# A change to a kernel

A Trainium2 kernel in raw Bass. Each change is traced through the code before it is run; then its result is given, and at the end why.

## The inputs

From the reference program:

~~~python
kernel_name = 'mk_gnn_resnorm_d2_gnn_r8_4a3870'
~~~

The reference program's inputs, by name, type and shape:

~~~text
x: float32 [12500, 64]
src: int32 [200000]
dst: int32 [200000]
edge_attr_32: float32 [200000, 32]
edge_type_8: int32 [200000]
L0_gnn_u: float32 [16, 32]
L0_gnn_W1: float32 [192, 64]
L0_gnn_b1: float32 [64]
L0_gnn_W2: float32 [160, 64]
L0_gnn_b2: float32 [64]
L1_gnn_fc_weight: float32 [8, 64, 64]
L1_gnn_attn_weight: float32 [8, 128, 1]
~~~

## The kernel

This version passes the check below. Parts that the changes do not touch are left out, as marked.

~~~python
import concourse.bass as bass
from concourse import mybir
from contextlib import ExitStack
import collections
F32 = mybir.dt.float32
BF16 = mybir.dt.bfloat16
I32 = mybir.dt.int32
ALU = mybir.AluOpType
ACT = mybir.ActivationFunctionType
AXX = mybir.AxisListType.X
P = 128
N = 12500
D = 64
DE = 32
R = 8
E = 200000
NB = -(-N // P)
NP = NB * P
NT = -(-E // P)
O = 8
# ... lines 21 to 23 left out
SO = -(-(NT + NB - 1) // (4 * O)) * 4
NS = SO * O
# ... lines 26 to 37 left out
assert NS >= NT + NB - 1 and NS % P == 0 and TO % Q == 0 and SO % Q == 0 and SO % G == 0
# ... lines 39 to 46 left out
def bank(ctx, nc, name, shape, dtype=F32):
    t = ctx.enter_context(nc.psum_tensor(name, [P, 512 if dtype is F32 else 1024], dtype))
# ... lines 49 to 80 left out
def phase_inputs(nc, A):
    with ExitStack() as ctx:
        sem = lambda n: ctx.enter_context(nc.semaphore(n))
        sb = lambda n, s, d: ctx.enter_context(nc.sbuf_tensor(n, s, d))
# ... lines 85 to 88 left out
        fct = A.rhs1[:, 0:R * D].rearrange("i (r c) -> i r c", c=D)
# ... lines 90 to 95 left out
        PART = [(0, 4), (4, QC)]
        pB = [[bank(ctx, nc, f"p_b{k}{h}", [P, b - a, 2 * D]) for h, (a, b) in enumerate(PART)] for k in range(2)]
# ... lines 98 to 103 left out
        block = ctx.enter_context(nc.Block())
# ... lines 105 to 107 left out
        def _(e):
# ... lines 109 to 126 left out
        def _(e):
# ... lines 128 to 147 left out
        def _(e):
# ... lines 149 to 163 left out
            for i, (q0, q1) in enumerate(CHUNKS):
                e.wait_ge(s_pb, i + 1)
                e.copy(pairs[:, q0:q0 + PART[0][1], :], pB[i % 2][0]).then_inc(s_be, 1)
        @block.tensor
        def _(e):
            e.wait_ge(s_wb, 32)
            for i, (q0, q1) in enumerate(CHUNKS):
# ... lines 171 to 174 left out
                for h, (a, b) in enumerate(PART):
                    for q in range(a, b):
                        last = e.matmul(pB[i % 2][h][:, q - a, :], xTB[:, q0 + q, :], A.W1b2[:, :], start=True, stop=True)
# ... lines 178 to 185 left out
        def _(e):
            done = Chain(e, s_v)
            def moved(i):
                q0, q1 = CHUNKS[i]
                e.wait_ge(s_pb, i + 1)
                e.tensor_copy(pairs[:, q0 + PART[1][0]:q1, :], pB[i % 2][1]).then_inc(s_bo, 1)
# ... lines 192 to 207 left out
            e.tensor_reduce(out=cnt[:, :], in_=gt[:, :, :].rearrange("p c k -> p (c k)"), axis=AXX, op=ALU.add).then_inc(s_cnt, 1)
# ... lines 209 to 229 left out
def phase_order(nc, A):
    with ExitStack() as ctx:
        sem = lambda n: ctx.enter_context(nc.semaphore(n))
        sb = lambda n, s, d: ctx.enter_context(nc.sbuf_tensor(n, s, d))
# ... lines 234 to 256 left out
        block = ctx.enter_context(nc.Block())
        flat = lambda a: a.rearrange("(c z) -> c z", z=1)
        @block.sync
        def _(e):
# ... lines 261 to 289 left out
        def _(e):
            bad = descends(e, A, "or_pool")
            with e.If(bad > 0):
# ... lines 293 to 296 left out
                with e.Fori(0, NTP) as t:
                    take(e, s_pos)
                    for k, (col, to, at) in enumerate(((0, flat(A.dst_s), posi), (1, A.srcT_s.rearrange("p (t z) -> (p t) z", z=1), posT),
# ... lines 300 to 302 left out
                        e.indirect_dma_start(out=to, in_=src, in_offset=None,
                                             out_offset=bass.IndirectOffsetOnAxis(ap=at[:, 0:1], axis=0)).then_inc(s_sc[k], 16)
        @block.vector
        def _(e):
            done = Chain(e, s_v)
            bad = descends(e, A, "or_dve")
            with e.If(bad > 0):
# ... lines 310 to 323 left out
                with e.Fori(0, NTP) as t:
# ... lines 325 to 328 left out
                    done(e.tensor_reduce(out=pos[:, :], in_=at[:, :], axis=AXX, op=ALU.add))
# ... lines 330 to 340 left out
        def _(e):
# ... lines 342 to 354 left out
        def _(e):
# ... lines 356 to 360 left out
def weave(*streams):
    streams = list(streams)
    while streams:
        for g in list(streams):
            if next(g, streams) is streams:
                streams.remove(g)
# ... lines 367 to 374 left out
def gathers(e, A, ring, table, idx, s_g, landed, used, summed, ping=None, echo=None, first=NT, free={}):
# ... lines 376 to 379 left out
    for t in range(NT):
# ... lines 381 to 385 left out
        if s >= RT and j in (2, 4, 6):
            e.wait_ge(summed, O * (s - RT + BEHIND - 1) + j)
        if j % 4 == 1 and t > first:
            e.wait_ge(echo, ECHO * ((t - first) // 4 + 1))
        e.indirect_dma_start(out=ring[:, place(t), :], out_offset=None, in_=table[:, :],
                             in_offset=bass.IndirectOffsetOnAxis(ap=idx[:, t:t + 1], axis=0)).then_inc(s_g[s % len(s_g)], 16)
# ... lines 392 to 401 left out
def phase_layer0(nc, A):
# ... lines 403 to 405 left out
    with ExitStack() as ctx:
        sem = lambda n: ctx.enter_context(nc.semaphore(n))
        sb = lambda n, s, d: ctx.enter_context(nc.sbuf_tensor(n, s, d))
        pb = lambda n, s: bank(ctx, nc, n, s)
        ring = sb("ring0", [P, RING, D], F32)
        OH = sb("oh0", [P, QO, O, P], F32)
        OHT = sb("oht0", [P, 2, O, P], BF16)
# ... lines 413 to 426 left out
        pM = ctx.enter_context(nc.psum_tensor("p0_m", [P, 4, 512], F32))
# ... lines 428 to 431 left out
        pT = pb("p0_t", [P, O, D])
        pS = [pb(f"p0_s{h}", [P, O, D]) for h in range(2)]
        pI = ctx.enter_context(nc.psum_tensor("p0_i", [P, 512], F32))
# ... lines 435 to 446 left out
        S = {n: sem("l0_" + n) for n in names}
# ... lines 448 to 453 left out
        block = ctx.enter_context(nc.Block())
        @block.sync
        def _(e):
# ... lines 457 to 475 left out
        def _(e):
            gathers(e, A, ring, A.Btab, idx, s_g, S["landed"], S["full"], S["acc"], S["ping"], S["echo"], EARLY, {XT0 // O: (T["a"], len(CHUNKS))})
        @block.scalar
        def _(e):
# ... lines 480 to 533 left out
            def relus(of):
                for s in range(QE):
                    attributes(s, of)
                for s in range(SO):
# ... lines 538 to 540 left out
                    if s % G == 0 and s + G < SO:
                        rows_loaded(e, A, drow, s_dr, S["oht"], s // G + 1)
                    if s and s + QE - 1 < SO:
# ... lines 544 to 552 left out
        def _(e):
# ... lines 554 to 622 left out
            for s in range(SO + 1):
                if s < SO:
                    e.reg_load(breg, A.brow[0:1, s * O:(s + 1) * O])
                    e.wait_ge(S["oht"], s + 1)
                    for j in range(O):
# ... lines 628 to 630 left out
                        e.matmul(parts(j), OHT[:, s % 2, j, :], A.A3[:, bass.ds(b, 1), :].rearrange("p a c -> p (a c)"),
# ... lines 632 to 646 left out
        def _(e):
# ... lines 648 to 653 left out
            def remainder(i):
# ... lines 655 to 658 left out
                for h in range(2):
                    ins = e.tensor_tensor(out=rA[:, i % 2, :, h, :], in0=pA[i % 2][h], in1=A3v[:, q0:q1, h, 0:D], op=ALU.subtract)
# ... lines 661 to 719 left out
            e.scalar_tensor_tensor(out=A.typT, in0=idx[:, :], scalar=float(R), in1=A.typT, op0=ALU.mult, op1=ALU.add).then_inc(T["ix"], 1)
# ... lines 721 to 734 left out
            def onehots(s):
                if s >= QO:
                    e.wait_ge(S["s"], s - QO + 1)
                e.tensor_tensor(out=OH[:, s % QO, :, :], in0=iota.unsqueeze(1).to_broadcast([P, O, P]),
                                in1=A.dstl[:, s * O:(s + 1) * O].unsqueeze(2).to_broadcast([P, O, P]),
                                op=ALU.is_equal)
                e.wait_ge(s_dr[s // G % 2], 16 * (s // G // 2 + 1))
                e.tensor_scalar(out=OHT[:, s % 2, :, :], in0=drow[:, s // G % 2, s % G, :, :], scalar1=A.kcol[:, 0:1], scalar2=None,
                                op0=ALU.is_equal).then_inc(S["oht"], 1)
            def summed(s, j):
                if s == 0 and j == 0:
                    e.wait_ge(T["zero"], 1)
                if j == 0:
                    e.wait_ge(S["s"], s + 1)
                if s or j:
                    e.wait_ge(S["acc"], s * O + j)
                b = e.snap(breg[j], min_val=0, max_val=NB)
                acc = A.acc0[:, bass.ds(b, 1), :]
                e.tensor_tensor(out=acc, in0=acc, in1=pS[s % 2][:, j:j + 1, :], op=ALU.add).then_inc(S["acc"], 1)
# ... lines 754 to 759 left out
            def added(s, j):
# ... lines 761 to 763 left out
                ins = e.tensor_tensor(out=pT[:, j:j + 1, :], in0=pT[:, j:j + 1, :], in1=full[:, bass.ds(t, 1), :], op=ALU.add)
# ... lines 765 to 767 left out
            onehots(0)
            for s in range(SO + 2):
                if s + 1 < SO:
                    onehots(s + 1)
                if s < SO:
                    if s:
                        e.wait_ge(S["msg"], s)
                    for h in range(2):
                        e.wait_ge(S[f"m{h}"], s + 1)
                        e.tensor_reduce(out=pT[:, h * H:(h + 1) * H, :], in_=half(h), axis=AXX, op=ALU.add).then_inc(T["dve"], 1)
                if s >= 2:
                    e.reg_load(breg, A.brow[0:1, (s - 2) * O:(s - 1) * O])
                if s < SO:
# ... lines 781 to 785 left out
                for j in range(O):
                    if s >= 2:
                        summed(s - 2, j)
                    if s < SO:
                        added(s, j)
def phase_mid(nc, A):
# ... lines 792 to 795 left out
    with ExitStack() as ctx:
        sem = lambda n: ctx.enter_context(nc.semaphore(n))
        sb = lambda n, s, d: ctx.enter_context(nc.sbuf_tensor(n, s, d))
# ... lines 799 to 805 left out
        Zst = sb("Z_stage", [P, ZR, 2, R, ZW], F32)
        Sst = sb("S_stage", [P, 2, QC, 2, 2 * R], F32)
        Spt = sb("S_parts", [P, 2, LNB, R, 4], BF16)
        b2 = sb("b2", [P, D], F32)
        brf = sb("block_row", [1, NS + 1], F32)
        awb = sb("aw_bcast", [P, R, 2 * D], F32)
        prod = sb("fc_aw", [P, 2, R, D], F32)
        rhsS = sb("rhs_s", [P, 4 * R], F32)
        fct = A.rhs1[:, 0:R * D].rearrange("i (r c) -> i r c", c=D)
# ... lines 815 to 819 left out
        turned = lambda k, n: pt[k % 2][:, 0:n * P].rearrange("p (q k) -> p q k", k=P)
        QS = [(0, 4), (4, QC)]
        pS = lambda k: pt[k][:, 3 * P:3 * P + (QS[k][1] - QS[k][0]) * 4 * R].rearrange("p (q c) -> p q c", c=4 * R)
        s_b2, s_pt, s_tc, s_w, s_o1, s_ln, s_sub, s_sq, s_var, s_root, s_x1 = (sem("mid_" + n) for n in (
            "b2 turned copied w2 o1 ln sub sq var root x1").split())
# ... lines 825 to 828 left out
        block = ctx.enter_context(nc.Block())
        Zv = A.Ztab.rearrange("(b p r) c -> p b (r c)", p=P, r=R)
# ... lines 831 to 836 left out
        use = {u: n for n, u in enumerate(USES)}
        @block.tensor
        def _(e):
            e.matmul(pz[0][0][:, 0:D], A.ones[0:1, :], A.b2row[0:1, :], start=True, stop=True).then_inc(s_b2, 1)
            def transposed(what, i, steps=(0, 1, 2)):
                n = use[what, i]
                for k in steps:
# ... lines 844 to 852 left out
                    for q in range(q0, q1):
                        b = i * LNB + 2 * q
                        src = (A.acc0 if what == "agg" else A.x1)[:, b:b + 2, :].rearrange("p b d -> p (b d)")
                        last = e.transpose(turned((3 * n + k) % 2, 3)[:, q - q0, :], src, A.ident[:, :])
# ... lines 857 to 870 left out
            def scores(i):
                e.wait_ge(s_tc, 3 * use["x1", i] + 3)
                if i == 0:
                    e.wait_ge(s_b2, 7)
                for k, (q0, q1) in enumerate(QS):
                    for q in range(q0, q1):
                        last = e.matmul(pS(k)[:, q - q0, :], x1T[:, i % 2, q, :], rhsS[:, :], start=True, stop=True)
                last.then_inc(s_ps, 1)
            def projected(i, q):
# ... lines 880 to 887 left out
                for h in range(2):
                    r = slice(h * D, (h + 1) * D)
                    last = e.matmul(pz[n % 2][h], x1T[r, i % 2, q, :], A.rhs1[r, 0:R * D], start=True, stop=True)
# ... lines 891 to 898 left out
            for i in range(NC):
                for q in range(QC):
                    projected(i, q)
                    if i == 0 and q == 1:
                        scores(0)
# ... lines 904 to 909 left out
                    if q == 5 and i + 1 < NC:
                        scores(i + 1)
        @block.scalar
        def _(e):
            e.dma_start(awb[:, :, :], A.aw_in.rearrange("r c z -> (r c z)").partition_broadcast(P)
                        .rearrange("p (r c) -> p r c", r=R)).then_inc(A.s_typ, 16)
# ... lines 916 to 918 left out
            def copied(what, i, steps=(0, 1, 2)):
# ... lines 920 to 926 left out
                for k in steps:
                    q0, q1 = T3[k]
                    e.wait_ge(s_pt, 3 * n + k + 1)
                    e.copy(to[:, i % 2, q0:q1, :], turned((3 * n + k) % 2, q1 - q0)).then_inc(s_tc, 1)
# ... lines 931 to 972 left out
        def _(e):
# ... lines 974 to 979 left out
            for half in range(2):
                e.wait_ge(s_b2, 5)
                for h in range(2):
                    r = slice(h * D, (h + 1) * D)
                    ins = e.tensor_reduce(out=rhsS[r, (2 * h + half) * R:(2 * h + half + 1) * R], in_=prod[r, half, :, :], axis=AXX, op=ALU.add)
# ... lines 985 to 988 left out
            def step(ins):
                nonlocal count
                count += 1
                ins.then_inc(s_ln, 1)
                return count
            def nodes(i):
# ... lines 995 to 999 left out
                for h in range(2):
                    ins = e.tensor_tensor(out=y.rearrange("p (q h) d -> p q h d", h=2)[:, :, h, :], in0=pw(i, h),
# ... lines 1002 to 1005 left out
                k = step(e.scalar_tensor_tensor(out=y, in0=y, scalar=0.0, in1=A.x1[:, blocks(i), :], op0=ALU.max, op1=ALU.add))
                yield
                e.wait_ge(s_ln, k)
                k = step(e.tensor_reduce(out=m, in_=y, axis=AXX, op=ALU.add))
# ... lines 1010 to 1016 left out
                else:
                    e.wait_ge(s_root, 1)
                e.tensor_reduce(out=v, in_=SQ[:, i % 2, :, :], axis=AXX, op=ALU.add).then_inc(s_var, 1)
                yield
                e.wait_ge(s_root, i + 2)
                k = step(e.reciprocal(out=v, in_=v))
                yield
                e.wait_ge(s_ln, k)
                e.tensor_tensor(out=A.x1[:, blocks(i), :], in0=y, in1=over(v), op=ALU.mult).then_inc(s_x1, 1)
            first, second = nodes(0), nodes(1)
            for k in (0, 0, 0, 0, 0, 0, 0, 1, 1, 1, 1, 1, 1, 1):
                next((first, second)[k], None)
            for i in range(NC):
                ahead = nodes(i + 2) if i + 2 < NC else iter(())
                for q in range(QC):
                    n = i * QC + q
                    e.wait_ge(s_z, n + 1)
                    if n >= ZR:
                        e.wait_ge(s_zd[n % ZR], 16 * (n // ZR))
                    e.tensor_copy(Zst[:, n % ZR, 0, :, 0:D], rel(pz[n % 2][0])).then_inc(s_zv, 1)
                    if q != 4:
                        next(ahead, None)
                    if q == QC - 1:
                        next(ahead, None)
                    if n == 2 * QC - 1:
                        e.wait_ge(s_cont, 1)
                        e.tensor_tensor(out=same[:, :], in0=brf[:, 1:NS + 1], in1=brf[:, 0:NS], op=ALU.is_equal).then_inc(s_cont, 1)
        @block.gpsimd
        def _(e):
            done = Chain(e, s_v)
            done(e.memset(Zst[:, :, :, :, D:D + 1], 1.0))
            done(e.memset(Spt[:, :, :, :, 3:4], 0.0))
            done(e.memset(A.S23[:, NB:NB + 1, :], 0.0))
            done(e.memset(brf[:, 0:1], -1.0))
            e.tensor_copy(brf[:, 1:NS + 1], A.brow[0:1, :]).then_inc(s_cont, 1)
            for i in range(NC):
                S = Sst[:, i % 2, :, :, :].rearrange("p q h c -> p (q h) c")
                src, dst = S[:, :, 0:R].unsqueeze(3), S[:, :, R:2 * R]
                ps = lambda k: Spt[:, i % 2, :, :, k:k + 1]
                pd = lambda k: A.S23[:, blocks(i), k * R:(k + 1) * R]
                e.wait_ge(s_se, i + 1)
                if i >= 2:
                    e.wait_ge(s_zp, QC * (i - 1))
                e.tensor_copy(ps(0), src)
                done(e.tensor_copy(pd(0), dst))
                e.tensor_tensor(out=src, in0=src, in1=ps(0), op=ALU.subtract)
                done(e.tensor_tensor(out=dst, in0=dst, in1=pd(0), op=ALU.subtract))
                e.tensor_copy(ps(1), src)
                done(e.tensor_copy(pd(1), dst))
                e.tensor_tensor(out=ps(2), in0=src, in1=ps(1), op=ALU.subtract)
                done(e.tensor_tensor(out=pd(2), in0=dst, in1=pd(1), op=ALU.subtract))
                e.sem_inc(s_pp, 1)
                for q in range(QC):
                    n = i * QC + q
                    if n >= ZR:
                        e.wait_ge(s_zd[n % ZR], 16 * (n // ZR))
                    e.tensor_copy(Zst[:, n % ZR, :, :, D + 1:D + 3],
                                  Spt[:, i % 2, 2 * q:2 * q + 2, :, :].bitcast(F32)).then_inc(s_zp, 1)
        @block.sync
        def _(e):
            for i, (q0, q1) in enumerate(CHUNKS):
                if i % 2 == 0:
                    e.dma_start(xT[:, q0:q1, :], A.xTA_in[:, q0:q1, :]).then_inc(A.s_xc[i], 16)
            for n in range(NQ):
                if n == QC:
                    e.dma_start(A.idx1[:, :], A.ix1_d).then_inc(s_ix, 16)
                    e.dma_start(A.typ1[:, :], A.typ_d).then_inc(s_ix, 16)
                    e.dma_start(A.trow[0:1, :, :].rearrange("a (c s) w -> a c (s w)", c=SC), A.rows_d[:, P:2 * P].unsqueeze(0)).then_inc(s_ix, 16)
                if n == 3 * QC:
                    e.wait_ge(s_cont, 2)
                    e.dma_start(A.cont_d.rearrange("(a k) -> a k", a=1), same[:, :]).then_inc(A.s_x, 16)
                if n == 4 * QC:
                    e.wait_ge(A.s_x, 32)
                    e.dma_start(A.cont1[:, :], A.cont_d.partition_broadcast(P)).then_inc(s_ix, 16)
                e.wait_ge(s_zv, n + 1)
                e.wait_ge(s_za, n + 1)
                e.wait_ge(s_zp, n + 1)
                e.dma_start(Zv[:, 2 * n:2 * n + 2, :], Zst[:, n % ZR, :, :, :].rearrange("p b r c -> p b (r c)")).then_inc(s_zd[n % ZR], 16)
            for k in range(ZR):
                e.wait_ge(s_zd[k], 16 * len(range(k, NQ, ZR)))
# ... lines 1097 to 1102 stand in the diff
        pb = lambda n, s: bank(ctx, nc, n, s)
        ring = sb("ring1", [P, RING, ZW], F32)
        ring_s = ring[:, :, :].bitcast(BF16)
        OH = sb("oh1", [P, QO, O, P], BF16)
        OHT = sb("oht1", [P, QT, O, P], BF16)
        drow = sb("drow1", [P, 2, G, O, P], BF16)
        OHe = sb("ohe", [P, 2, O, P], F32)
        OHx = sb("ohx", [P, 2, O, P], F32)
        idx, typ, cont = A.idx1, A.typ1, A.cont1
        trow, xrow = A.trow, A.xrow
        TY = sb("ty", [P, 3, O, R], BF16)
        pr = sb("prod", [P, O, 3 * R], F32)
        ev = sb("ev", [P, QV, O], F32)
        ms = sb("mslot", [P, O], F32)
        mr = sb("mrun", [P, QV * O + 1], F32)
        m3 = sb("m3", [P, 2, O, 3], BF16)
        rem = sb("mrem", [P, O], F32)
        fd = sb("fd", [P, QV, O], F32)
        ff = sb("ff", [P, QV, O], F32)
        md = sb("md", [P, O], F32)
# ... lines 1123 to 1133 stand in the diff
        s_dr = [sem(f"l1_dr{q}") for q in range(2)]
        s_io = sem("l1_io")
        block = ctx.enter_context(nc.Block())
        @block.sync
        def _(e):
            for g in range(SO // G):
                rows_loaded(e, A, drow, s_dr, S["oht"], g)
        @block.gpsimd
        def _(e):
            gathers(e, A, ring, A.Ztab, idx, s_g, S["landed"], S["s"], S["acc"])
        @block.scalar
        def _(e):
            def weights(s):
                r, o = s % QV, s % 2
                e.wait_ge(S["ed"], s + 1)
                e.activation(ex[:, o, :], ed[:, o, :], ACT.Exp).then_inc(S["ex"], 1)
                e.activation(ff[:, r, :], fd[:, r, :], ACT.Exp)
                e.wait_ge(S["ex"], s + 1)
                for j in range(O):
                    ins = e.activation(OHx[:, o, j, :], OH[:, s % QO, j, :], ACT.Copy, scale=ex[:, o, j:j + 1])
                ins.then_inc(S["ohx"], 1)
            def scored(s):
                e.wait_ge(S["ev"], s + 1)
                for j in range(O):
# ... lines 1158 to 1166 stand in the diff
            breg = [e.alloc_register(f"l1pb{j}") for j in range(O)]
            treg = [e.alloc_register(f"l1pt{j}") for j in range(O)]
            ureg = [e.alloc_register(f"l1pu{j}") for j in range(O)]
            xreg = e.alloc_register("l1px")
            landed = e.alloc_register("l1pn")
            def scores(s):
                e.reg_load(breg, A.brow[0:1, s * O:(s + 1) * O])
                e.reg_load(treg, trow[0:1, s, :])
                e.reg_load(xreg, xrow[0:1, s, 0:1])
                e.reg_alu(landed, xreg, 0, ALU.max)
                e.wait_ge(S["oht"], s + 1)
                if s:
                    e.wait_ge(S["ev"], s)
                for j in range(O):
                    b = e.snap(breg[j], min_val=0, max_val=NB)
                    e.matmul(pE[:, j, :], OHT[:, s % QT, j, :], A.S23[:, bass.ds(b, 1), :], start=True, stop=False)
                    if j == 0:
                        e.wait_ge(S["landed"], e.snap(landed, min_val=1, max_val=TO))
                    t = e.snap(treg[j], min_val=0, max_val=RING - 1)
                    part = ring_s[:, bass.ds(t, 1), 2 * D + 2:2 * D + 5].rearrange("p a i -> p (a i)")
                    last = e.matmul(pE[:, j, :], A.ident_h[:, :], part.unsqueeze(2).to_broadcast([P, 3, R]), start=False, stop=True)
                last.then_inc(S["e"], 1)
            def turned(s):
                e.wait_ge(S["ohe"], s + 1)
                for j in range(O):
                    last = e.transpose(pX[:, j, :], OHe[:, s % 2, j, :], A.ident[:, :])
                last.then_inc(S["x"], 1)
# ... lines 1194 to 1200 stand in the diff
                    e.reg_load(ureg, trow[0:1, s, :])
                    e.wait_ge(S["ohx"], s + 1)
                for j in range(4 * h, 4 * h + 4):
                    t = e.snap(ureg[j], min_val=0, max_val=RING - 1)
# ... lines 1205 to 1221 stand in the diff
            breg = [e.alloc_register(f"l1vb{j}") for j in range(O)]
            e.tensor_copy(iota, A.iota[:, 0:P]).then_inc(s_io, 1)
            done(e.memset(mr[:, :], 0.0))
            done(e.memset(A.acc1[:, :, :], 0.0))
            count = collections.Counter()
            def step(ins):
                count["dve"] += 1
                ins.then_inc(S["ty"], 1)
            def stepped():
                e.wait_ge(S["ty"], count["dve"])
            def onehots(s):
                e.tensor_tensor(out=OH[:, s % QO, :, :], in0=iota.unsqueeze(1).to_broadcast([P, O, P]),
                                in1=A.dstl[:, s * O:(s + 1) * O].unsqueeze(2).to_broadcast([P, O, P]), op=ALU.is_equal)
                e.tensor_tensor(out=TY[:, s % 3, :, :], in0=iota[:, 0:R].unsqueeze(1).to_broadcast([P, O, R]),
                                in1=typ[:, s * O:(s + 1) * O].unsqueeze(2).to_broadcast([P, O, R]), op=ALU.is_equal)
                e.wait_ge(s_dr[s // G % 2], 16 * (s // G // 2 + 1))
                e.tensor_scalar(out=OHT[:, s % QT, :, :], in0=drow[:, s // G % 2, s % G, :, :], scalar1=A.kcol[:, 0:1], scalar2=None,
                                op0=ALU.is_equal).then_inc(S["oht"], 1)
            def scores(s):
                e.wait_ge(S["e"], s + 1)
                e.wait_ge(S["oht"], s + 1)
                step(e.tensor_tensor(out=pr[:, :, :].rearrange("p s (a r) -> p s a r", r=R),
                                     in0=pE.rearrange("p s (a r) -> p s a r", r=R),
                                     in1=TY[:, s % 3, :, :].unsqueeze(2).to_broadcast([P, O, 3, R]), op=ALU.mult))
                stepped()
                e.tensor_reduce(out=ev[:, s % QV, :], in_=pr[:, :, :], axis=AXX, op=ALU.add).then_inc(S["ev"], 1)
            def maxima(s):
                r = s % QV
                run, last = mr[:, r * O + 1:(r + 1) * O + 1], mr[:, r * O:(r + 1) * O]
                now = cont[:, s * O:(s + 1) * O]
                part = lambda i: m3[:, s % 2, :, i:i + 1]
                if r == 0:
                    step(e.tensor_copy(mr[:, 0:1], mr[:, QV * O:QV * O + 1]))
                e.wait_ge(S["x"], s + 1)
                step(e.tensor_reduce(out=ms[:, :], in_=pX[:, :, :], axis=AXX, op=ALU.max))
                yield
                stepped()
                step(e.tensor_tensor_scan(out=run, data0=now, data1=ms[:, :], initial=mr[:, r * O:r * O + 1], op0=ALU.mult, op1=ALU.max))
                yield
                stepped()
                step(e.tensor_copy(part(0), run.unsqueeze(2)))
                step(e.tensor_tensor(out=fd[:, r, :], in0=last, in1=now, op=ALU.mult))
                yield
                stepped()
                step(e.tensor_tensor(out=rem[:, :].unsqueeze(2), in0=run.unsqueeze(2), in1=part(0), op=ALU.subtract))
                step(e.tensor_tensor(out=fd[:, r, :], in0=fd[:, r, :], in1=run, op=ALU.subtract))
                yield
                stepped()
                step(e.tensor_copy(part(1), rem[:, :].unsqueeze(2)))
                yield
                stepped()
                e.tensor_tensor(out=part(2), in0=rem[:, :].unsqueeze(2), in1=part(1), op=ALU.subtract).then_inc(S["m3"], 1)
            def sums(s):
                e.reg_load(breg, A.brow[0:1, s * O:(s + 1) * O])
                for j in range(O):
                    if j == 0:
                        e.wait_ge(S["s0"], s + 1)
                    elif j == 4:
                        e.wait_ge(S["s"], s + 1)
                    if s or j:
                        e.wait_ge(S["acc"], s * O + j)
                    b = e.snap(breg[j], min_val=0, max_val=NB)
                    acc = A.acc1[:, bass.ds(b, 1), :]
                    e.scalar_tensor_tensor(out=acc, in0=acc, scalar=ff[:, s % QV, j:j + 1], in1=pS[s % 2][j // 4][:, j % 4:j % 4 + 1, :],
                                           op0=ALU.mult, op1=ALU.add).then_inc(S["acc"], 1)
# ... lines 1287 to 1307 stand in the diff
    with ExitStack() as ctx:
        sem = lambda n: ctx.enter_context(nc.semaphore(n))
        sb = lambda n, s, d: ctx.enter_context(nc.sbuf_tensor(n, s, d))
        Y = sb("Yo", [P, NB, D], F32)
        SQ = sb("SQo", [P, 2, LNB, D], F32)
        den = sb("den", [P, NB, 1], F32)
        mean = bank(ctx, nc, "po_mean", [P, CH, LNB])
        rstd = bank(ctx, nc, "po_rstd", [P, CH, LNB])
        var = sb("var_o", [P, CH, LNB], F32)
        s_raw, s_y, s_mean, s_sub, s_sq, s_var, s_root, s_rs, s_out, s_oa, s_od = (sem("out_" + n) for n in (
            "raw y mean sub sq var root rstd out out_act dma").split())
        HV = 8
        block = ctx.enter_context(nc.Block())
        LAST = N - (NB - 1) * P
        sl = lambda i: slice(i * LNB, (i + 1) * LNB)
        over = lambda st: st.unsqueeze(2).to_broadcast([P, LNB, D])
        @block.gpsimd
        def _(e):
            e.wait_ge(s_mean, 2)
            for i in range(1, CH):
                e.tensor_tensor(out=Y[:, sl(i), :], in0=A.acc1[:, sl(i), 0:D], in1=den[:, sl(i), :].to_broadcast([P, LNB, D]),
                                op=ALU.mult).then_inc(s_raw, 1)
                e.wait_ge(s_raw, i)
                e.tensor_tensor(out=Y[:, sl(i), :], in0=Y[:, sl(i), :], in1=A.x1[:, sl(i), :], op=ALU.add).then_inc(s_y, 1)
        @block.vector
        def _(e):
            e.tensor_scalar(out=den[:, :, :], in0=A.acc1[:, 0:NB, D:D + 1], scalar1=1e-20, scalar2=None, op0=ALU.max).then_inc(s_mean, 1)
            e.wait_ge(s_mean, 1)
            e.reciprocal(out=den[:, :, :], in_=den[:, :, :]).then_inc(s_mean, 1)
            e.wait_ge(s_mean, 2)
            e.tensor_tensor(out=Y[:, sl(0), :], in0=A.acc1[:, sl(0), 0:D], in1=den[:, sl(0), :].to_broadcast([P, LNB, D]),
                            op=ALU.mult).then_inc(s_mean, 1)
            e.wait_ge(s_mean, 3)
            e.tensor_tensor(out=Y[:, sl(0), :], in0=Y[:, sl(0), :], in1=A.x1[:, sl(0), :], op=ALU.add).then_inc(s_mean, 1)
            def centred(i):
                if i:
                    e.wait_ge(s_y, i)
                else:
                    e.wait_ge(s_mean, 4)
                e.tensor_reduce(out=mean[:, i, :], in_=Y[:, sl(i), :], axis=AXX, op=ALU.add).then_inc(s_mean, 1)
            def subtracted(i):
                e.wait_ge(s_mean, i + 5)
                e.scalar_tensor_tensor(out=Y[:, sl(i), :], in0=over(mean[:, i, :]), scalar=-1.0 / D, in1=Y[:, sl(i), :],
                                       op0=ALU.mult, op1=ALU.add).then_inc(s_sub, 1)
            def varied(i):
                e.wait_ge(s_sq, i + 1)
                e.tensor_reduce(out=var[:, i, :], in_=SQ[:, i % 2, :, :], axis=AXX, op=ALU.add).then_inc(s_var, 1)
            def inverted(i):
                e.wait_ge(s_root, i + 1)
                e.reciprocal(out=rstd[:, i, 0:HV], in_=var[:, i, 0:HV]).then_inc(s_rs, 1)
                e.reciprocal(out=var[:, i, HV:], in_=var[:, i, HV:]).then_inc(s_rs, 1)
            def scaled(i):
                e.wait_ge(s_rs, 2 * i + 1)
                of = slice(i * LNB, i * LNB + HV)
                e.tensor_tensor(out=A.x1[:, of, :], in0=Y[:, of, :], in1=rstd[:, i, 0:HV].unsqueeze(2).to_broadcast([P, HV, D]),
                                op=ALU.mult).then_inc(s_out, 1)
            centred(0)
            subtracted(0)
            for i in range(CH):
                if i + 1 < CH:
                    centred(i + 1)
                varied(i)
                if i + 1 < CH:
                    subtracted(i + 1)
                inverted(i)
                scaled(i)
        @block.scalar
        def _(e):
            def squared(i):
                e.wait_ge(s_sub, i + 1)
                if i >= 2:
                    e.wait_ge(s_var, i - 1)
                e.activation(SQ[:, i % 2, :, :], Y[:, sl(i), :], ACT.Square).then_inc(s_sq, 1)
            def rooted(i):
                e.wait_ge(s_var, i + 1)
                e.activation(var[:, i, :], var[:, i, :], ACT.Sqrt, scale=1.0 / D, bias=A.epsb[:, 0:1]).then_inc(s_root, 1)
            def scaled(i):
                e.wait_ge(s_rs, 2 * i + 2)
                for k in range(HV, LNB):
                    ins = e.activation(A.x1[:, i * LNB + k, :], Y[:, i * LNB + k, :], ACT.Copy, scale=var[:, i, k:k + 1])
# ... lines 1388 to 1395 left out
        def _(e):
# ... lines 1397 to 1404 left out
class Arrays:
    pass
def build(nc, A):
    with ExitStack() as ctx:
        sb = lambda n, s, d, c=ctx: c.enter_context(nc.sbuf_tensor(n, s, d))
# ... lines 1410 to 1423 left out
        A.rhs1 = sb("rhs1", [P, R * (D + 2)], F32)
# ... lines 1425 to 1433 left out
        A.xrow = A.tabs[64:65, 0:SO * WX].rearrange("a (s w) -> a s w", w=WX)
# ... lines 1435 to 1440 left out
        A.s_typ = ctx.enter_context(nc.semaphore("typ_loaded"))
        A.s_xc = [ctx.enter_context(nc.semaphore(f"x_chunk{i}")) for i in range(len(CHUNKS))]
        A.s_x = ctx.enter_context(nc.semaphore("x_loaded"))
# ... lines 1444 to 1449 left out
        A.S23 = sb("S23", [P, NB + 1, 3 * R], BF16)
# ... lines 1451 to 1457 left out
def kernel(**inputs):
# ... lines 1459 to 1510 left out
    A.Ztab = dr("Ztab", (NP * R, ZW), F32)
# ... lines 1512 to 1514 left out
~~~

## The check

Each version is built for the chip and then run in the instruction-level simulator with its race detector on. The run must end, and the outputs must be finite and agree with the reference within bounds. A version can fail by a data race, a semaphore race, a deadlock, NaN or inf, wrong values, a read of memory that it has not written, or a refusal by the build. The simulator fills memory that was never written with NaN and refuses most reads of bytes that still belong to an earlier tile.

## Change 1, to the kernel above

~~~diff
--- before.py
+++ after.py
@@ -1097,6 +1097,7 @@
             e.wait_ge(s_ix, 64)
 def phase_layer1(nc, A):
     QO, QT, QV = 7, 5, 4
+    END = SO - 6
     with ExitStack() as ctx:
         sem = lambda n: ctx.enter_context(nc.semaphore(n))
         sb = lambda n, s, d: ctx.enter_context(nc.sbuf_tensor(n, s, d))
@@ -1123,11 +1124,14 @@
         ed = sb("ed", [P, 2, O], F32)
         ex = sb("ex", [P, 2, O], F32)
         pX = ctx.enter_context(nc.psum_tensor("p1_x", [P, O, P], F32))
-        pE = pb("p1_e", [P, O, 3 * R])
+        p_e = ctx.enter_context(nc.psum_tensor("p1_e", [P, 512], F32))
+        pE = p_e[:, 0:O * 3 * R].rearrange("p (a b) -> p a b", b=3 * R)
         iota = pb("p1_iota", [P, P])
         p_s = [[ctx.enter_context(nc.psum_tensor(f"p1_s{i}{h}", [P, 512], F32)) for h in range(2)] for i in range(2)]
         pS = [[t[:, 0:4 * (D + 1)].rearrange("p (j c) -> p j c", c=D + 1) for t in pair] for pair in p_s]
         pB = [pair[1][:, 512 - 3 * O:512].rearrange("p (j c) -> p j c", c=3) for pair in p_s]
+        pBE = p_e[:, O * 3 * R:O * 3 * R + 3 * O].rearrange("p (j c) -> p j c", c=3)
+        spreads = lambda s: pB[s % 2] if s < END - 1 else pBE
         names = "oht e ev ohe x m3 b ed ohx s0 s acc dve ex ty landed".split()
         S = {n: sem("l1_" + n) for n in names}
         s_g = [sem(f"l1_g{q}") for q in range(4)]
@@ -1158,9 +1162,11 @@
                     ins = e.activation(OHe[:, s % 2, j, :], OH[:, s % QO, j, :], ACT.Relu, scale=ev[:, s % QV, j:j + 1])
                 ins.then_inc(S["ohe"], 1)
             for s in range(SO + 2):
+                if s >= END:
+                    weights(s - 2)
                 if s < SO:
                     scored(s)
-                if s >= 2:
+                if 2 <= s < END:
                     weights(s - 2)
         @block.tensor
         def _(e):
@@ -1194,7 +1200,7 @@
             def spread(s):
                 e.wait_ge(S["m3"], s + 1)
                 for j in range(O):
-                    last = e.matmul(pB[s % 2][:, j, :], OHT[:, s % QT, j, :], m3[:, s % 2, j, :], start=True, stop=True)
+                    last = e.matmul(spreads(s)[:, j, :], OHT[:, s % QT, j, :], m3[:, s % 2, j, :], start=True, stop=True)
                 last.then_inc(S["b"], 1)
             def summed(s, h):
                 if h == 0:
@@ -1205,17 +1211,31 @@
                     last = e.matmul(pS[s % 2][h][:, j % 4, :], OHx[:, s % 2, j, :], ring[:, bass.ds(t, 1), 0:D + 1], start=True, stop=True)
                 last.then_inc(S["s" if h else "s0"], 1)
             scores(0)
-            for s in range(SO + 3):
-                if 1 <= s <= SO:
+            for s in range(END):
+                if s:
+                    turned(s - 1)
+                scores(s + 1)
+                if s >= 3:
+                    summed(s - 3, 0)
+                if s:
+                    spread(s - 1)
+                if s >= 3:
+                    summed(s - 3, 1)
+            for s in range(END, SO + 2):
+                if s <= SO:
                     turned(s - 1)
                 if s + 1 < SO:
                     scores(s + 1)
-                if s >= 3:
-                    summed(s - 3, 0)
-                if 1 <= s <= SO:
+                if s == END:
+                    for h in range(2):
+                        summed(s - 3, h)
+                if s < SO:
+                    summed(s - 2, 0)
+                if s <= SO:
                     spread(s - 1)
-                if s >= 3:
-                    summed(s - 3, 1)
+                if s >= SO:
+                    summed(s - 2, 0)
+                summed(s - 2, 1)
         @block.vector
         def _(e):
             done = Chain(e, S["dve"])
@@ -1287,21 +1307,30 @@
                     yield
             def shifted(s):
                 e.wait_ge(S["b"], s + 1)
-                step(e.tensor_reduce(out=md[:, :], in_=pB[s % 2], axis=AXX, op=ALU.add))
+                step(e.tensor_reduce(out=md[:, :], in_=spreads(s), axis=AXX, op=ALU.add))
                 stepped()
                 e.scalar_tensor_tensor(out=ed[:, s % 2, :], in0=ev[:, s % QV, :], scalar=0.0, in1=md[:, :],
                                        op0=ALU.max, op1=ALU.subtract).then_inc(S["ed"], 1)
             e.wait_ge(s_io, 1)
             onehots(0)
             onehots(1)
-            for s in range(SO + 4):
+            for s in range(END):
+                scores(s)
+                onehots(s + 2)
+                weave(*([maxima(s - 1)] if s else []), *([sums(s - 4)] if s >= 4 else []))
+                if s >= 2:
+                    shifted(s - 2)
+            for s in range(END, SO + 3):
+                if s == END:
+                    for _ in sums(s - 4):
+                        pass
+                if s < SO + 2:
+                    shifted(s - 2)
                 if s < SO:
                     scores(s)
                 if s + 2 < SO:
                     onehots(s + 2)
-                weave(*([maxima(s - 1)] if 1 <= s <= SO else []), *([sums(s - 4)] if s >= 4 else []))
-                if 2 <= s < SO + 2:
-                    shifted(s - 2)
+                weave(*([maxima(s - 1)] if s <= SO else []), sums(s - 3))
 def phase_out(nc, A):
     LNB = 14
     CH = NB // LNB
~~~

### Trace

1. The hunks in order.
 - 1097: adds `END = SO - 6`.
 - 1123: `p_e` is now the handle of the whole-bank tensor `p1_e`. `pE` is its columns 0..191, `pBE` its columns 192..215, and `spreads(s)` chooses `pB[s % 2]` or `pBE`.
 - 1158: on ScalarE, `weights(s-2)` goes before `scored(s)` from END on.
 - 1194: `spread` writes `spreads(s)`.
 - 1205: the TensorE loop is split; the tail runs `summed(s-2)` instead of `summed(s-3)`.
 - 1287: `shifted` reads `spreads(s)`; the VectorE loop is split; the tail puts `shifted` first and runs `sums(s-3)`.

2. Numbers. NB = 98 and NT = 1563, so SO = ceil(1660/32)*4 = 208 and END = 202. `spreads` uses `pBE` from s = 201 on.

3. Does every index still run exactly once?
 - TensorE head, s = 0..201: turned 0..200, scores 1..202 (plus 0 beforehand), summed 0..198, spread 0..200.
 - TensorE tail, s = 202..209: turned 201..207, scores 203..207, summed 199 then 200..207, spread 201..207. Trips 208 and 209 issue `summed(206)` and `summed(207)`, half 0 from the `s >= SO` branch.
 - VectorE: head sums 0..197, then 198, then 199..207 in trips 202..210. shifted is 0..199, then 200..207. maxima is 0..200, then 201..207. scores reaches 207.
 - ScalarE: weights 0..199, then 200..207.
 All are complete and in rising order, so the counts on `s0`, `s`, `acc`, `b`, `ed` and `ohx` keep their meaning.

4. Shapes and space. `O * 3 * R` = 192, plus 24 = 216 of 512 fp32 columns, inside one 2 KiB bank. The banks are pX 2, p_e 1, iota 1 and p_s 4, which is 8. `pE.rearrange("p s (a r) -> p s a r", r=R)` splits a contiguous 24. `pBE[:, j, :]` has 3 fp32 columns, legal for a matmul output, and `tensor_reduce` has that single PSUM input.

5. Does sharing p_e break the accumulation in `scores`? Each j issues start=True and then start=False directly after it on TensorE, with no `spread` between. The Trainium skill's PSUM page says `first_mm` clears the bank's written-bits but not its data. A later `spread` therefore leaves the 192 score columns readable, and no open group loses its bits.

6. Bank collision on p_e: tail trip s of TensorE writes it in `scores(s+1)` and `spread(s-1)`; VectorE reads it in `shifted(s-2)` and `scores(s)`.
 - `scores(s+1)` begins with `e.wait_ge(S["ev"], s)` at its own argument, so ev >= s+1, which VectorE's `scores(s)` raises after both reads. The write follows the reads.
 - `spread(s-1)` comes after that on TensorE. VectorE's next p_e read is `shifted(s-1)`, waiting for b >= s, which the last matmul of `spread(s-1)` raises. Putting `shifted` ahead of `scores` matters here: `scores(s+1)` with only the `e` wait could have read while `spread` was writing.
 - First use: spread(201) in trip 202 follows scores(203), which waits for ev 203. VectorE then meets shifted(201) in trip 203 at b 202. Ordered.
 - Trip 207 has no `scores(208)`. spread(206) waits m3 207 from maxima(206), issued by VectorE after shifted(205) and scores(207). Trip 208: spread(207) waits m3 208, behind shifted(206). The single `pBE` is never overwritten early.

7. The old `pB` banks at the join. spread(200), trip 201, writes `pB[0]` in `p_s[0][1]`, and summed(198,1) writes the same bank straight after. Can VectorE read it meanwhile at b 201? In trip 202, `for _ in sums(s - 4)` runs sums(198) first, whose j = 4 waits for s >= 199, the end of summed(198,1). Only then comes shifted(200). TensorE next writes `p_s[1]` with summed(199), and returns to `p_s[0]` with summed(200,0), which waits ohx 201, raised after ed 201, raised by shifted(200). No overlap is left.

8. pS banks in the tail. sums(s-3) reads parity s-1 while TensorE's summed(s-2) writes parity s. summed(s-1) in trip s+1 waits ohx s, from ed s, from shifted(s-1) in VectorE trip s+1, which follows sums(s-3). For s = 202: sums(199) on `p_s[1]` against summed(200) on `p_s[0]`; summed(201) waits for shifted(201). Spread is off these banks, which the lag of two needs.

9. Deadlock at the join.
 - VectorE 202: sums(198) needs summed(198), TensorE 201; shifted(200) needs spread(200), TensorE 201; scores(202) needs e 203, TensorE 201.
 - TensorE 202: turned(201) needs scored(201), ScalarE 201; scores(203) needs ev 203 from VectorE 202; summed(199) needs weights(199), ScalarE 201; summed(200,0) needs weights(200), ScalarE 202, which needs only shifted(200).
 - spread(201) needs maxima(201), woven with sums(199), which blocks on s0 200 and s 200. Both halves of summed(199) stand before spread(201). The circle does not close.

10. A middle tail trip, 205. sums(202) needs summed(202), TensorE 204. summed(203) needs weights(203), from shifted(203), from spread(203), TensorE 204. spread(204) needs maxima(204), from turned(204). All point backward. Trip 208: spread(207) is before summed(206,0), whose ohx 207 comes from shifted(206) on b 207. Trip 209: shifted(207) needs b 208. VectorE 210 has only sums(207). It ends.

11. SBUF rings with the shorter lag.
 - OHx[s%2]: weights(s) overwrites what summed(s-2) read; ed s+1 follows sums(s-2), which waited on `s`. For s = 200, sums(198) precedes shifted(200); for 201, sums(199) is in trip 202.
 - m3: maxima(201) replaces slot 199; spread(199) was confirmed by shifted(199).
 - OHT, 5 slots: onehots(s+2) replaces s-3, last read by spread(s-3), confirmed by shifted(s-3).
 - OH, 7 slots, replaces s-5: weights(s-5) was proved by earlier sums.
 - ff, fd and ev, 4 slots: the old readers are at least as far behind as before.
 - OHe: scored(s) waits ev s+1, from scores(s) on TensorE, issued after turned(s-2).
 - pX: turned(s-1) follows spread(s-2), whose m3 came after the pX read.

12. Same-engine data on VectorE: shifted reads `ev` of s-2, now without a scores(s) before it. Its b wait hangs causally on ohe and hence on ev s-1. `md` is guarded by `stepped()`. `stepped` counts in emission order, and `weave` emits in program order.

13. Gathers wait on `acc` and `s`. The bodies' lag constants are left out, but before each `scores(s+1)` the tail has at least as many sums finished or reachable as the head had, sums(198) included, so no gather is held longer than before.

14. Weighing. No fault was met. The riskiest new access is `spread` into `pBE`, in the bank VectorE reads for scores; it is closed by the `ev` wait in TensorE's `scores` and by `e.wait_ge(S["b"], s + 1)` ahead of the moved `scores`. At the end of the loop the m3 wait takes over. The forecast is a pass; the remaining doubt lies in the unseen gather lines.

Verdict before the run: it passes the check (chance of passing: 90 in 100).

### Result

The version passed the check. It also gave the right result on a Trainium2 chip.

## Why change 1 passed

A near version failed with a data race:

~~~text
PsumBankConflict: PSUM bank conflict (core 0): DVE READ(p1_s11) and the earlier PE WRITE(p1_s11) both use PSUM bank 7, partitions 0-31, and nothing orders them: the earlier instruction is PE instruction #12973 and engine DVE is only synchronized with PE instructions through #12961.
Prior Instruction I-141634 :  PE Matmult out=[dt.float32@p1_s11_set+509:[[512, 128], [1, 3]]] in=[dt.bfloat16@m3_set+45:[[48, 128], [1, 3]], dt.bfloat16@oht1_set+1920:[[5120, 128], [1, 128]]] start_tensor_calc=True stop_tensor_calc=True tile_size=(128, 128) tile_position=(0, 0)  update:S[l1_b]++1
[cut]
~~~

From that version to this one:

~~~diff
--- before.py
+++ after.py
@@ -1125,9 +1125,12 @@
         ex = sb("ex", [P, 2, O], F32)
         pX = ctx.enter_context(nc.psum_tensor("p1_x", [P, O, P], F32))
-        pE = pb("p1_e", [P, O, 3 * R])
+        p_e = ctx.enter_context(nc.psum_tensor("p1_e", [P, 512], F32))
+        pE = p_e[:, 0:O * 3 * R].rearrange("p (a b) -> p a b", b=3 * R)
         iota = pb("p1_iota", [P, P])
         p_s = [[ctx.enter_context(nc.psum_tensor(f"p1_s{i}{h}", [P, 512], F32)) for h in range(2)] for i in range(2)]
         pS = [[t[:, 0:4 * (D + 1)].rearrange("p (j c) -> p j c", c=D + 1) for t in pair] for pair in p_s]
         pB = [pair[1][:, 512 - 3 * O:512].rearrange("p (j c) -> p j c", c=3) for pair in p_s]
+        pBE = p_e[:, O * 3 * R:O * 3 * R + 3 * O].rearrange("p (j c) -> p j c", c=3)
+        spreads = lambda s: pB[s % 2] if s < END - 1 else pBE
         names = "oht e ev ohe x m3 b ed ohx s0 s acc dve ex ty landed".split()
         S = {n: sem("l1_" + n) for n in names}
@@ -1198,5 +1201,5 @@
                 e.wait_ge(S["m3"], s + 1)
                 for j in range(O):
-                    last = e.matmul(pB[s % 2][:, j, :], OHT[:, s % QT, j, :], m3[:, s % 2, j, :], start=True, stop=True)
+                    last = e.matmul(spreads(s)[:, j, :], OHT[:, s % QT, j, :], m3[:, s % 2, j, :], start=True, stop=True)
                 last.then_inc(S["b"], 1)
             def summed(s, h):
@@ -1305,5 +1308,5 @@
             def shifted(s):
                 e.wait_ge(S["b"], s + 1)
-                step(e.tensor_reduce(out=md[:, :], in_=pB[s % 2], axis=AXX, op=ALU.add))
+                step(e.tensor_reduce(out=md[:, :], in_=spreads(s), axis=AXX, op=ALU.add))
                 stepped()
                 e.scalar_tensor_tensor(out=ed[:, s % 2, :], in0=ev[:, s % QV, :], scalar=0.0, in1=md[:, :],
~~~

The tight place is the tail's `weave(..., sums(s - 3))`. `sums(s-3)` and `spread(s-1)` have the same parity, so with `pB[s % 2]` both use `p_s[s % 2 ^ 1][1]`. In the old loop `sums(s-4)` had the opposite parity, and that protected it.

Program order within VectorE does not help. `maxima(s-1)` has five yields, so its `S["m3"]` increment is issued after `sums` j = 4. The reads for j = 5, 6, 7 come after TensorE has been released into `spread(s-1)`. Nothing makes those reads and those writes wait for each other.

The near version shows this: a DVE read of `p1_s11` against a PE write of `p1_s11_set+509` that raises `l1_b`. Offset 509 is 488 + 21, so j = 7. `m3_set+45` is slot 1, and `oht1_set+1920` is slot 1, j = 7. These fit s = 201, so the DVE read is likely in `sums(199)`, though the message does not print it.

`spreads = lambda s: pB[s % 2] if s < END - 1 else pBE` moves exactly s = 201 onward into the `p_e` bank. There the `ev` wait in TensorE's `scores` and the `b` wait in `shifted`, placed before `scores`, order the accesses; for `spread(206)` and `spread(207)`, which have no later `scores` on TensorE ahead of them, the `m3` wait does it instead. The deciding rule, an ordering for any two engines on one bank, comes from the message and the PSUM page.

The trace in hindsight. The forecast was right. Steps 6 and 8 decided it. Step 8's "Spread is off these banks, which the lag of two needs" names the hazard but does not show the `m3` release in mid-`sums`, which is what makes the near version race. Step 6 orders the new bank, with END = 202 and first use at s = 201.

Step 13 rested on left-out lines (RT and BEHIND); the pass settles that doubt, and also the join's deadlock question in steps 9 and 10.

To carry over. When a change shortens a software-pipeline lag over parity-indexed PSUM banks, recompute which other writer now shares the reader's bank, and look for the exact instruction whose semaphore releases that writer inside an interleaved pair of streams.
